# A change to a kernel

A Trainium2 kernel in Tile for eight cores. Each change is traced through the code before it is run; then its result is given, and at the end why.

## The inputs

From the reference program:

~~~python
kernel_name = 'mk_adj_resnorm_d2_adj_256_572df4'
def setup_float32(seed: int = 0):
    np.random.seed(seed)
    _w = jnp.asarray
    def _rec_inputs():
        import jax
        import jax.numpy as jnp
        _gk = jax.random.key(0)
        x = -0.0002928 + 1 * jax.random.normal(jax.random.fold_in(_gk, 1), (16, 1024, 256), jnp.float32)
        _a = jax.random.bernoulli(jax.random.fold_in(_gk, 2), 0.015625, (1024, 1024))
        _a = jnp.logical_or(_a, jnp.swapaxes(_a, -1, -2))
        _a = jnp.logical_or(_a, jnp.eye(1024, dtype=bool))
        _af = _a.astype(jnp.float32)
        _af = _af * jax.random.uniform(jax.random.fold_in(_gk, 3), (1024, 1024), jnp.float32, 0.05, 5.06092)
        adj = _af
        return x, adj
    x, adj = _rec_inputs()
    def _L0_gnn_setup():
        import jax, jax.numpy as jnp
        import numpy as np
        HEADS = 4
        key = jax.random.key(0)
        k1, k2, k3 = jax.random.split(key, 3)
        B, N, C = (16, 1024, 256)
        x = jax.random.normal(k1, (B, N, C), dtype=jnp.float32)
        para = jnp.ones((1, C, 32, 32), dtype=jnp.float32)
        adj = jax.random.normal(k2, (N, N), dtype=jnp.float32)
        kv_w = jax.random.normal(k3, (C, 2 * C), dtype=jnp.float32) * 0.02
        return {'x': x, 'para': para, 'adj': adj, 'kv_w': kv_w}
    _L0_gnn_all = _L0_gnn_setup()
    _L0_gnn_in = {k: v for k, v in _L0_gnn_all.items() if k in ('para', 'kv_w', )}
    del _L0_gnn_all
    def _L1_gnn_setup():
        import jax, jax.numpy as jnp
        import numpy as np
        N = 6890
        B = 32
        IN_DIM = 256
        HID_DIM = 128
        def _make_adj(key):
            a = jax.random.uniform(key, (N, N), dtype=jnp.float32)
            a = (a < 0.001).astype(jnp.float32)
            a = jnp.maximum(a, a.T)
            deg = jnp.sum(a, axis=1, keepdims=True)
            return a / jnp.maximum(deg, 1.0)
        def _graph_conv(x, adj, w_loop, w_neigh, b):
            loop = jnp.einsum('bnd,dh->bnh', x, w_loop)
            neigh = jnp.einsum('nm,bmh->bnh', adj, jnp.einsum('bnd,dh->bnh', x, w_neigh))
            return loop + neigh + b
        key = jax.random.key(0)
        k = jax.random.split(key, 8)
        s1 = 1.0 / np.sqrt(IN_DIM)
        s2 = 1.0 / np.sqrt(HID_DIM)
        return {'x': jax.random.normal(k[0], (B, N, IN_DIM), dtype=jnp.float32), 'adj': _make_adj(k[1]), 'w1_loop': jax.random.normal(k[2], (IN_DIM, HID_DIM), dtype=jnp.float32) * s1, 'w1_neigh': jax.random.normal(k[3], (IN_DIM, HID_DIM), dtype=jnp.float32) * s1, 'b1': jnp.zeros((HID_DIM,), dtype=jnp.float32), 'w2_loop': jax.random.normal(k[4], (HID_DIM, IN_DIM), dtype=jnp.float32) * s2, 'w2_neigh': jax.random.normal(k[5], (HID_DIM, IN_DIM), dtype=jnp.float32) * s2, 'b2': jnp.zeros((IN_DIM,), dtype=jnp.float32)}
    _L1_gnn_all = _L1_gnn_setup()
    _L1_gnn_in = {k: v for k, v in _L1_gnn_all.items() if k in ('w1_loop', 'w1_neigh', 'b1', 'w2_loop', 'w2_neigh', 'b2', )}
    del _L1_gnn_all
    return {
        "x": x,
        "adj": adj,
        "L0_gnn_para": _L0_gnn_in["para"],
        "L0_gnn_kv_w": _L0_gnn_in["kv_w"],
        "L1_gnn_w1_loop": _L1_gnn_in["w1_loop"],
        "L1_gnn_w1_neigh": _L1_gnn_in["w1_neigh"],
        "L1_gnn_b1": _L1_gnn_in["b1"],
        "L1_gnn_w2_loop": _L1_gnn_in["w2_loop"],
        "L1_gnn_w2_neigh": _L1_gnn_in["w2_neigh"],
        "L1_gnn_b2": _L1_gnn_in["b2"],
    }
def setup_inputs():
    return {k: jnp.asarray(v).astype(jnp.bfloat16) for k, v in setup_float32(0).items()}
~~~

## The kernel

This version passes the check below. Parts that the changes do not touch are left out, as marked.

~~~python
import concourse.bass as bass
import concourse.tile as tile
from concourse import mybir
from concourse.libnrt import (
    PhysicalAddress,
    get_dma_mask_from_physical,
    logical_to_physical_core_id,
)
from concourse.masks import make_identity
_N_CORES = 8
F32 = mybir.dt.float32
BF16 = mybir.dt.bfloat16
# ... lines 13 to 15 left out
NB = 2
N = 1024
C = 256
REC_LO = 1e-30
REC_HI = 1e26
def input_shard_spec():
    return {"x": (("core_a", "core_b", "hbm"), None, None)}
# ... lines 23 to 48 stand in the diff
    out = outs[0]
    kscale = (1.0 + 1e-06) / (8.0 + 1e-06)
    from contextlib import ExitStack
# ... lines 52 to 58 stand in the diff
        x_nat = [keep.tile([128, 8, C], BF16, name=f"xn{b}") for b in range(NB)]
        adj_n = keep.tile([128, 8, N], BF16, name="adj_n")
        adjT = keep.tile([128, 8, N], BF16, name="adjT")
        para = const.tile([128, 2, N], BF16, name="para")
        kvw = const.tile([128, 2, 2 * C], BF16, name="kvw")
        w1n = const.tile([128, 2, 128], BF16, name="w1n")
        w1l = const.tile([128, 2, 128], BF16, name="w1l")
        w2n = const.tile([128, C], BF16, name="w2n")
        w2l = const.tile([128, C], BF16, name="w2l")
        b1b = const.tile([128, 1], BF16, name="b1b")
        b1 = const.tile([128, 1], F32, name="b1")
        b2p = const.tile([128, C], BF16, name="b2p")
        ones = const.tile([128, 128], BF16, name="ones")
        ident = const.tile([128, 128], BF16, name="ident")
# ... lines 73 to 82 stand in the diff
        nc.sync.dma_start_transpose(out=xT[1][:], in_=x[1])
        nc.sync.dma_start(out=x_nat[1][:], in_=x[1].rearrange("(t p) c -> p t c", p=128))
        nc.vector.memset(ones[:], 1.0)
        nc.gpsimd.memset(mhalf[:], -0.5)
        make_identity(nc, ident[:])
        nc.sync.dma_start(out=w1n[:], in_=ins["L1_gnn_w1_neigh"][:, :].rearrange("(k p) m -> p k m", p=128))
        nc.sync.dma_start(out=w1l[:], in_=ins["L1_gnn_w1_loop"][:, :].rearrange("(k p) m -> p k m", p=128))
        nc.sync.dma_start(out=w2n[:], in_=ins["L1_gnn_w2_neigh"][:, :])
        nc.sync.dma_start(out=w2l[:], in_=ins["L1_gnn_w2_loop"][:, :])
        nc.sync.dma_start(out=b1b[:], in_=ins["L1_gnn_b1"][:].unsqueeze(1))
        nc.gpsimd.memset(b2p[:], 0.0)
        nc.sync.dma_start(out=b2p[0:1, :], in_=ins["L1_gnn_b2"][:].unsqueeze(0))
        nc.gpsimd.tensor_copy(out=b1[:], in_=b1b[:])
        nc.sync.dma_start_transpose(out=adjT[:], in_=adj[:, :])
        c_bc = [keep.tile([128, 512 if b == 0 else N], F32, name=f"cbc{b}") for b in range(NB)]
        nbias = [keep.tile([128, 8], F32, name=f"nb{b}") for b in range(NB)]
# ... lines 99 to 105 stand in the diff
        wgp = ctx.enter_context(tc.sbuf_pool(name="wgp", bufs=9))
        pp = ctx.enter_context(tc.sbuf_pool(name="pp", bufs=17))
# ... lines 108 to 114 stand in the diff
            if eng == "a":
                nc.scalar.activation(out=out, in_=in_, func=ACT.Copy)
# ... lines 117 to 162 stand in the diff
            if h is None:
                nc.scalar.activation(out=th[:].rearrange("p a m -> p (a m)"), in_=c_bc[b][:], func=ACT.Tanh,
                                     bias=nbias[b][:, u:u + 1], scale=1.0 / 512.0)
                aj = adj_n[:, u, :].rearrange("p (a m) -> p a m", a=2)
            else:
                src = cps[b][:, 0:512] if h == 0 else c_bc[b][:]
                for j in range(2):
                    nc.scalar.activation(out=th[:, j, :], in_=src, func=ACT.Tanh,
                                         bias=nbias[b][:, 2 * u + j:2 * u + j + 1], scale=1.0 / 512.0)
                aj = adj_n[:, 2 * u:2 * u + 2, h * 512:(h + 1) * 512]
            thi = th[:].bitcast(mybir.dt.uint16)
            nc.vector.tensor_scalar(out=thi, in0=thi, scalar1=0x7FFF, scalar2=None, op0=ALU.bitwise_and)
            if sub_eng == "p":
                nc.gpsimd.tensor_scalar(out=th[:], in0=th[:], scalar1=1.0, scalar2=-1.0, op0=ALU.mult, op1=ALU.add)
            else:
                nc.vector.tensor_scalar(out=th[:], in0=th[:], scalar1=1.0, scalar2=None, op0=ALU.subtract)
            g = wgp.tile([128, 2, 512], BF16, name="wgt")
            nc.vector.tensor_tensor(out=g[:], in0=th[:], in1=aj, op=ALU.mult)
            for j in range(2):
                if h is None:
                    wg[b, j, u] = g[:, j, :]
                else:
                    wg[b, h, 2 * u + j] = g[:, j, :]
# ... lines 186 to 220 stand in the diff
                nc.tensor.matmul(s[:, i, :], lhsT=kT[b][i * 64:(i + 1) * 64, pr, mt * 128:(mt + 1) * 128],
                                 rhs=qT[b][i * 64:(i + 1) * 64, pr, h * 512:(h + 1) * 512], start=True, stop=True)
# ... lines 223 to 250 stand in the diff
            mv = l1.tile([128, n, 2], F32, name="mv" + tag, bufs=4)
            rs = l1.tile([128, n], F32, name="rs" + tag, bufs=4)
            for j in range(n):
                nc.vector.bn_stats(out=st[:, j, :], in_=src[:, j0 + j, :])
            for j in range(n):
                nc.vector.bn_aggr(out=mv[:, j, :], in_=st[:, j, :])
            ve = l1.tile([128, n], F32, name="ve" + tag, bufs=4)
            nc.vector.tensor_scalar(out=ve[:], in0=mv[:, :, 1], scalar1=float(eps), scalar2=None, op0=ALU.add)
            nc.gpsimd.tensor_tensor(out=rs[:], in0=ve[:], in1=mhalf[:, 0:n], op=ALU.pow)
            return mv, rs
        y3 = {}
        t1 = {}
        yT = {}
        hT = {}
        uT = {}
        def l1_tiles(b):
            if b not in yT:
                yT[b] = l1.tile([128, 2, N], BF16, name="yT", bufs=2)
                t1[b] = l1.tile([128, 8, 128], BF16, name="t1", bufs=2)
                hT[b] = l1.tile([128, N], BF16, name="h1T", bufs=2)
# ... lines 271 to 297 stand in the diff
                    for k in range(2):
# ... lines 299 to 386 stand in the diff
            cnt = l1.tile([128, 1], F32, name="cnt", bufs=2)
            cb = l1.tile([128, 1], BF16, name="cb", bufs=2)
            ci = l1.tile([128, 1], mybir.dt.int32, name="ci", bufs=2)
            rv = recs[b][:].rearrange("p a c -> p (a c)")
            nc.vector.tensor_scalar(out=ok[:], in0=rv, scalar1=REC_LO, scalar2=None, op0=ALU.is_ge)
            nc.vector.scalar_tensor_tensor(out=ok2[:], in0=rv, scalar=REC_HI, in1=ok[:], op0=ALU.is_le, op1=ALU.mult)
            nc.vector.tensor_reduce(out=cnt[:], in_=ok2[:], op=ALU.add, axis=mybir.AxisListType.X)
# ... lines 394 to 398 left out
        def fallback(b, ci):
            ET = mybir.EngineType
            val = nc.values_load(ci[0:1, 0:1], engines=[ET.PE, ET.Activation, ET.DVE, ET.Pool], min_val=0, max_val=4096)
            with tc.If(val < 4096):
                for h in range(2):
                    fp = l1.tile([128, 4, C], BF16, name="fp", bufs=1)
                    for j in range(4):
# ... lines 406 to 412 stand in the diff
                                                 rhs=kT[b][i * 64:(i + 1) * 64, pr, hh * 512:(hh + 1) * 512],
                                                 start=True, stop=True)
# ... lines 415 to 422 stand in the diff
                                                 accum_out=den[:])
                            nc.vector.reciprocal(out=den[:], in_=den[:])
                            wt = wtile([128, 8, 128], BF16)
                            for mt in range(8):
                                nc.tensor.transpose(wt[:, mt, :], fe[:, mt * 128:(mt + 1) * 128], ident[:])
                            ft = scb[:, N:2 * N].rearrange("p (t c) -> p t c", t=8)
                            nc.vector.tensor_copy(out=ft, in_=wt[:])
                            wo = wtile([128, 64])
                            for mt in range(8):
                                nc.tensor.matmul(wo[:], lhsT=ft[:, mt, :], rhs=vA[b][:, mt, hd, 0:64],
                                                 start=(mt == 0), stop=(mt == 7))
# ... lines 434 to 456 stand in the diff
            state["n"] += 1
            lo, hi = t0 * 128, (t0 + nt) * 128
            sv = stage[:, b, lo * C:hi * C]
            ov = out[:, :, :].rearrange("(r b) n c -> b r n c", b=2)[b]
            nc.sync.dma_start(out=ov[0, lo:hi].rearrange("(t p) c -> p t c", p=128), in_=o[:])
            for arm in tc.SwitchCoreId([mybir.EngineType.Pool], n=256):
                par = arm.node_id_4 & 1
                rank = arm.logical % 8
                base = arm.logical % 128 - rank
                root = logical_to_physical_core_id(base, par, trn_type="TRN2")
                if rank == 0:
                    if not state["entered"]:
                        cc.wait_entry_barrier(synchronizes=[stage[:]])
                    total = 0
                    for r in range(1, 8):
                        ps = logical_to_physical_core_id(base + r, par, trn_type="TRN2")
                        total += get_dma_mask_from_physical(ps, root).bit_count()
                    cc.wait_inc(sem, total, acquire=[sv])
                else:
                    pa = PhysicalAddress.from_phys(root, node_id=arm.node_id_4)
                    cc.remote_dma(sv[rank].rearrange("(t p c) -> p t c", p=128, c=C), o[:], remote_sem=sem,
                                  pid=pa.pnc, routing_id=pa.rid,
                                  dma_engine_mask=get_dma_mask_from_physical(arm.pa.phys, root))
            state["entered"] = True
            with tc.If(pid == 0):
                nc.sync.dma_start(out=ov[1:8, lo:hi].rearrange("r (p f) c -> p r (f c)", p=128),
                                  in_=sv[1:8].rearrange("r (p f) -> p r f", p=128))
# ... lines 484 to 540 stand in the diff
~~~

## The check

Each version is built for the chip and then run in the instruction-level simulator with its race detector on. The run must end, and the outputs must be finite and agree with the reference within bounds. A version can fail by a data race, a semaphore race, a deadlock, NaN or inf, wrong values, a read of memory that it has not written, or a refusal by the build. The simulator fills memory that was never written with NaN and refuses most reads of bytes that still belong to an earlier tile. Tile gives a tile its slot at its first write; tiles of one tag take their slots in the order in which the code first writes them, while other ready work may be reordered; a deadlock over slots is found when the kernel is built.

## Change 1, to the kernel above

~~~diff
--- before.py
+++ after.py
@@ -23,26 +23,43 @@
 class Background:
     def __init__(self):
         self.gens = []
-    def push(self, gen, front=False):
-        if front:
-            self.gens.insert(0, gen)
-        else:
-            self.gens.append(gen)
-    def run(self, budget):
-        spent = 0
-        while self.gens and spent < budget:
-            try:
-                spent += next(self.gens[0])
-            except StopIteration:
-                self.gens.pop(0)
+        self.ready = {}
+        self.t = 0.0
+        self.hold = None
+    def push(self, gen):
+        self.gens.append(gen)
+        self.ready[id(gen)] = self.t
+    def _advance(self, gen):
+        try:
+            kind, ns = next(gen)
+        except StopIteration:
+            self.gens.remove(gen)
+            self.hold = None
+            return
+        if kind != "gap":
+            self.t += ns
+        self.hold = gen if kind == "hold" else None
+        self.ready[id(gen)] = self.t + (ns if kind == "gap" else 0)
+    def fill(self, until):
+        while self.t < until:
+            gen = self.hold or next((g for g in self.gens if self.ready[id(g)] <= self.t), None)
+            if gen is None:
+                return
+            self._advance(gen)
     def finish(self, gen):
         while gen in self.gens:
-            try:
-                next(self.gens[0])
-            except StopIteration:
-                self.gens.pop(0)
+            ready = [g for g in self.gens if self.ready[id(g)] <= self.t]
+            if self.hold:
+                self._advance(self.hold)
+            elif gen in ready:
+                self._advance(gen)
+            elif ready:
+                self._advance(ready[0])
+            else:
+                self.t = min(self.ready[id(g)] for g in self.gens)
     def flush(self):
-        self.run(1e18)
+        while self.gens:
+            self.finish(self.gens[0])
 def kernel(tc: tile.TileContext, ins: dict, outs: list) -> None:
     nc = tc.nc
     x, adj = ins["x"], ins["adj"]
@@ -52,7 +69,9 @@
     with ExitStack() as ctx:
         const = ctx.enter_context(tc.sbuf_pool(name="const", bufs=1))
         keep = ctx.enter_context(tc.sbuf_pool(name="keep", bufs=1))
-        psum = ctx.enter_context(tc.psum_pool(name="psum", bufs=2))
+        psum = ctx.enter_context(tc.psum_pool(name="psum", bufs=3))
+        ctx.enter_context(tc.manual_schedule(engines={mybir.EngineType.PE}))
+        bg = Background()
         pid = nc.sync.partition_id()
         nc.scalar.preload_act_table(ACT.Exp)
         xT = [keep.tile([128, 2, N], BF16, name=f"xT{b}") for b in range(NB)]
@@ -73,10 +92,10 @@
         mhalf = const.tile([128, 8], F32, name="mhalf")
         adj_v = adj[:, :].rearrange("(t p) m -> p t m", p=128)
         nc.sync.dma_start_transpose(out=xT[0][:], in_=x[0])
+        nc.sync.dma_start(out=kvw[:], in_=ins["L0_gnn_kv_w"][:, :].rearrange("(k p) m -> p k m", p=128))
         for t in range(0, 8, 4):
             nc.sync.dma_start(out=adj_n[:, t:t + 4, 0:512], in_=adj_v[:, t:t + 4, 0:512])
         nc.sync.dma_start(out=x_nat[0][:], in_=x[0].rearrange("(t p) c -> p t c", p=128))
-        nc.sync.dma_start(out=kvw[:], in_=ins["L0_gnn_kv_w"][:, :].rearrange("(k p) m -> p k m", p=128))
         pv_ = ins["L0_gnn_para"][:, :, :, :].rearrange("a (k p) h w -> p (a k) (h w)", p=128)
         nc.sync.dma_start(out=para[:], in_=pv_)
         nc.sync.dma_start(out=adj_n[:, :, 512:1024], in_=adj_v[:, :, 512:1024])
@@ -99,7 +118,7 @@
         kT = [keep.tile([128, 2, N], BF16, name=f"kT{b}") for b in range(NB)]
         qT = [keep.tile([128, 2, N], BF16, name=f"qT{b}") for b in range(NB)]
         vA = [keep.tile([128, 8, 4, 65], BF16, name=f"vA{b}") for b in range(NB)]
-        recs = [keep.tile([128, 4, 8], F32, name=f"recs{b}") for b in range(NB)]
+        recs = [keep.tile([128, 8, 4], F32, name=f"recs{b}") for b in range(NB)]
         for b in range(NB):
             nc.gpsimd.memset(vA[b][:, :, :, 64:65], 1.0)
         ph = ctx.enter_context(tc.sbuf_pool(name="ph", bufs=2))
@@ -108,7 +127,7 @@
         l1 = ctx.enter_context(tc.sbuf_pool(name="l1", bufs=1))
         stage = nc.dram_tensor("stage", [8, NB, N * C], BF16)
         def wtile(shape, dt=F32):
-            return psum.tile(shape, dt, tag="w", name="w")
+            return psum.tile(shape, dt, tag="w", name="w", bufs=2)
         def stile(shape):
             return psum.tile(shape, F32, tag="s", name="s")
         def evac(eng, out, in_):
@@ -117,46 +136,48 @@
             else:
                 nc.vector.tensor_copy(out=out, in_=in_)
         cps = {}
-        def cstats(b):
+        def nb_part(b):
             w2 = wtile([128, 8])
             for t in range(8):
                 for k in range(2):
                     nc.tensor.matmul(w2[:, t:t + 1], lhsT=xT[b][:, k, t * 128:(t + 1) * 128], rhs=ones[:, 0:1],
                                      start=(k == 0), stop=(k == 1))
             nc.vector.tensor_scalar(out=nbias[b][:], in0=w2[:], scalar1=-1.0 / 512.0, scalar2=None, op0=ALU.mult)
-            yield 500
-            w = wtile([128, N])
+        def c_part(b, h, w):
+            for k in range(2):
+                nc.tensor.matmul(w, lhsT=ones[:], rhs=xT[b][:, k, h * 512:(h + 1) * 512], start=(k == 0), stop=(k == 1))
+        def cstats(b):
+            nb_part(b)
+            yield "pe", 500
             for h in range(2):
-                for k in range(2):
-                    nc.tensor.matmul(w[:, h * 512:(h + 1) * 512], lhsT=ones[:], rhs=xT[b][:, k, h * 512:(h + 1) * 512],
-                                     start=(k == 0), stop=(k == 1))
-            if b == 0:
-                cps[0] = w
-                nc.vector.tensor_copy(out=c_bc[b][:], in_=w[:, 512:1024])
-            else:
-                nc.vector.tensor_copy(out=c_bc[b][:], in_=w[:])
-            yield 1050
-        def kproj(b, eng, tile_of):
+                w = wtile([128, 512])
+                c_part(b, h, w[:])
+                nc.vector.tensor_copy(out=c_bc[b][:, h * 512:(h + 1) * 512], in_=w[:])
+                yield "pe", 525
+        def k_part(b, kc, h, w):
+            for k in range(2):
+                nc.tensor.matmul(w, lhsT=kvw[:, k, kc * 128:(kc + 1) * 128], rhs=xT[b][:, k, h * 512:(h + 1) * 512],
+                                 start=(k == 0), stop=(k == 1))
+        def v_part(b, t, w):
+            for k in range(2):
+                nc.tensor.matmul(w, lhsT=xT[b][:, k, t * 128:(t + 1) * 128], rhs=kvw[:, k, C:2 * C],
+                                 start=(k == 0), stop=(k == 1))
+        def v_evac(b, t0, t1_, w, eng):
+            evac(eng, vA[b][:, t0:t1_, :, 0:64], w.rearrange("p t (h d) -> p t h d", h=4))
+        def kproj(b):
             for kc in range(2):
-                w = tile_of([128, N])
-                for k in range(2):
-                    for h in range(2):
-                        nc.tensor.matmul(w[:, h * 512:(h + 1) * 512], lhsT=kvw[:, k, kc * 128:(kc + 1) * 128],
-                                         rhs=xT[b][:, k, h * 512:(h + 1) * 512], start=(k == 0), stop=(k == 1))
-                evac(eng, kT[b][:, kc, :], w[:])
-                yield 1050
-        def vproj(b, eng):
-            for g in range(2):
-                w = wtile([128, 4, C])
-                for j in range(4):
-                    t = g * 4 + j
-                    for k in range(2):
-                        nc.tensor.matmul(w[:, j, :], lhsT=xT[b][:, k, t * 128:(t + 1) * 128],
-                                         rhs=kvw[:, k, C:2 * C], start=(k == 0), stop=(k == 1))
-                    if j == 1:
-                        yield 525
-                evac(eng, vA[b][:, g * 4:(g + 1) * 4, :, 0:64], w[:].rearrange("p t (h d) -> p t h d", h=4))
-                yield 525
+                for h in range(2):
+                    w = wtile([128, 512])
+                    k_part(b, kc, h, w[:])
+                    evac("v", kT[b][:, kc, h * 512:(h + 1) * 512], w[:])
+                    yield "pe", 525
+        def vproj(b):
+            for g in range(4):
+                w = wtile([128, 2, C])
+                for j in range(2):
+                    v_part(b, g * 2 + j, w[:, j, :])
+                v_evac(b, g * 2, g * 2 + 2, w[:], "v")
+                yield "pe", 525
         wg = {}
         def wg_unit(b, h, u, sub_eng):
             th = ph.tile([128, 2, 512], F16, name="th", bufs=3)
@@ -186,35 +207,38 @@
         def wg_units(b, h, sub_eng):
             for u in range(8 if h is None else 4):
                 wg_unit(b, h, u, sub_eng)
-                yield 500
+                act(1100)
+                yield "gap", 1500
+        def g_evac(b, h, ct, w):
+            tmp = ph.tile([128, 512], BF16, name="gtmp", bufs=2)
+            nc.vector.tensor_tensor(out=tmp[:], in0=w, in1=para[:, ct, h * 512:(h + 1) * 512], op=ALU.mult)
+            nc.vector.tensor_scalar(out=qT[b][:, ct, h * 512:(h + 1) * 512], in0=tmp[:], scalar1=-1.0, scalar2=0.0,
+                                    op0=ALU.mult, op1=ALU.max)
         def gpart(b, h):
-            w = wtile([128, 2, 512])
+            for ct in range(2):
+                w = wtile([128, 512])
+                for t in range(8):
+                    nc.tensor.matmul(w[:], lhsT=x_nat[b][:, t, ct * 128:(ct + 1) * 128], rhs=wg[b, h, t],
+                                     start=(t == 0), stop=(t == 7))
+                    if t % 2:
+                        yield "hold", 525
+                g_evac(b, h, ct, w[:])
             for t in range(8):
-                g = wg.pop((b, h, t))
-                for ct in range(2):
-                    nc.tensor.matmul(w[:, ct, :], lhsT=x_nat[b][:, t, ct * 128:(ct + 1) * 128], rhs=g,
-                                     start=(t == 0), stop=(t == 7))
-                yield 525
-            tmp = ph.tile([128, 2, 512], BF16, name="gtmp", bufs=1)
-            for ct in range(2):
-                nc.vector.tensor_tensor(out=tmp[:, ct, :], in0=w[:, ct, :], in1=para[:, ct, h * 512:(h + 1) * 512], op=ALU.mult)
-                nc.vector.tensor_scalar(out=qT[b][:, ct, h * 512:(h + 1) * 512], in0=tmp[:, ct, :], scalar1=-1.0, scalar2=0.0,
-                                        op0=ALU.mult, op1=ALU.max)
-            yield 0
-        def interleave(a, b_):
-            done = object()
-            while True:
-                u = next(a, done)
-                v = next(b_, done) if (u is not done) else done
-                if u is done:
-                    break
-                yield (u if u is not done else 0) + (v if v is not done else 0)
-            yield from b_
+                wg.pop((b, h, t))
+            flags.add(("g", b, h))
         def chain(*gens):
             for g in gens:
                 yield from g
+        flags = set()
+        def after(f0, f1, gen):
+            while f0 not in flags or f1 not in flags:
+                yield "gap", 300
+            yield from gen
         pre = {}
         Pt = {}
+        sched = {"act": 0.0, "done": []}
+        def act(ns):
+            sched["act"] = max(sched["act"], bg.t) + ns
         def step(b, h, pr, mt):
             s = stile([128, 2, 512])
             for i in range(2):
@@ -223,28 +247,31 @@
             p = pp.tile([128, 2, 512], BF16, name="p")
             nc.scalar.activation(out=p[:], in_=s[:], func=ACT.Exp, scale=float(kscale))
             Pt[b, h, pr, mt] = p
+            bg.t += 263 if mt % 2 == 0 else 480
+            sched["act"] = max(sched["act"], bg.t + 150) + 904
+            sched["done"].append(sched["act"])
         def pre_tile(b, h):
             if (b, h) not in pre:
                 pre[b, h] = l1.tile([128, 4, C], BF16, name="pre", bufs=2)
             return pre[b, h]
-        def pv_norm(b, h, pr, w, j0, j1):
-            wv = w[:, j0:j1, 0:130].rearrange("p t (h d) -> p t h d", d=65)
-            rec = recs[b][:, h * 2 + pr, j0 * 2:j1 * 2].rearrange("p (t h) -> p t h", h=2)
-            nc.vector.reciprocal(out=rec, in_=wv[:, :, :, 64])
-            nc.vector.tensor_tensor(
-                out=pre_tile(b, h)[:, j0:j1, pr * 128:(pr + 1) * 128].rearrange("p t (h d) -> p t h d", d=64),
-                in0=wv[:, :, :, 0:64], in1=rec.unsqueeze(3).to_broadcast([128, j1 - j0, 2, 64]), op=ALU.mult)
+        def pv_norm(b, h, pr, i, w, j0, j1):
+            rec = recs[b][:, (h * 2 + pr) * 2 + i, j0:j1]
+            nc.vector.reciprocal(out=rec, in_=w[:, j0:j1, 64])
+            c0 = pr * 128 + i * 64
+            nc.vector.tensor_tensor(out=pre_tile(b, h)[:, j0:j1, c0:c0 + 64], in0=w[:, j0:j1, 0:64],
+                                    in1=rec.unsqueeze(2).to_broadcast([128, j1 - j0, 64]), op=ALU.mult)
         def pv(b, h, pr):
-            w = wtile([128, 4, 256])
+            yield "gap", 1300
             ps = [Pt.pop((b, h, pr, mt)) for mt in range(8)]
-            for j in range(4):
-                for i in range(2):
+            for i in range(2):
+                w = wtile([128, 4, 65])
+                for j in range(4):
                     for mt in range(8):
-                        nc.tensor.matmul(w[:, j, i * 65:(i + 1) * 65], lhsT=ps[mt][:, i, j * 128:(j + 1) * 128],
+                        nc.tensor.matmul(w[:, j, :], lhsT=ps[mt][:, i, j * 128:(j + 1) * 128],
                                          rhs=vA[b][:, mt, pr * 2 + i, :], start=(mt == 0), stop=(mt == 7))
-                yield 600
-            pv_norm(b, h, pr, w, 0, 4)
-            yield 0
+                    yield "hold", 290
+                pv_norm(b, h, pr, i, w, 0, 4)
+            flags.add(("pv", b, h, pr))
         def ln_stats(src, j0, j1, eps, tag):
             n = j1 - j0
             st = l1.tile([128, n, 6], F32, name="st" + tag, bufs=4)
@@ -271,27 +298,41 @@
                 uT[b] = l1.tile([128, N], BF16, name="uT", bufs=2)
                 for h in range(2):
                     y3[b, h] = l1.tile([128, 4, C], BF16, name="y3", bufs=4)
-        def l1_front(b, h, p, tail=False):
+        def l1_front(b, h, p=None, tail=False):
             l1_tiles(b)
+            redo = p is not None
+            p = pre_tile(b, h) if p is None else p
             step_ = 2 if tail else 4
+            ys = {}
             for j0 in range(0, 4, step_):
                 j1 = j0 + step_
                 add_eng = nc.vector if tail else nc.gpsimd
                 add_eng.tensor_tensor(out=p[:, j0:j1, :], in0=p[:, j0:j1, :], in1=x_nat[b][:, h * 4 + j0:h * 4 + j1, :],
                                       op=ALU.add)
                 mv, rs = ln_stats(p, j0, j1, 1e-5, "a%d" % step_)
-                y = l1.tile([128, step_, C], BF16, name="y%d" % step_, bufs=2 if tail else 1)
+                if redo:
+                    y = l1.tile([128, 2 * N], BF16, name="scr", bufs=1)[:, 0:N].rearrange("p (t c) -> p t c", t=4)
+                else:
+                    y = l1.tile([128, step_, C], BF16, name="y%d" % step_, bufs=2 if tail else 1)[:]
                 for j in range(step_):
                     nc.vector.tensor_scalar(out=y[:, j, :], in0=p[:, j0 + j, :], scalar1=mv[:, j, 0:1], scalar2=rs[:, j:j + 1],
                                             op0=ALU.subtract, op1=ALU.mult)
+                ys[j0] = y
+            yield "gap", 8000
+            for j0 in range(0, 4, step_):
+                j1 = j0 + step_
+                y = ys[j0]
                 w = wtile([128, 2, step_ * 128], BF16)
                 for ct in range(2):
                     for j in range(step_):
                         nc.tensor.transpose(w[:, ct, j * 128:(j + 1) * 128], y[:, j, ct * 128:(ct + 1) * 128], ident[:])
                 n0 = (h * 4 + j0) * 128
                 evac("a" if tail else "v", yT[b][:, :, n0:n0 + step_ * 128], w[:])
-                nc.gpsimd.tensor_scalar(out=y3[b, h][:, j0:j1, :], in0=y[:], scalar1=3.0, scalar2=0.0, op0=ALU.mult, op1=ALU.add)
-                yield 150 * step_
+                nc.gpsimd.tensor_scalar(out=y3[b, h][:, j0:j1, :], in0=y, scalar1=3.0, scalar2=0.0, op0=ALU.mult, op1=ALU.add)
+                yield "pe", 150 * step_
+            yield "gap", 1500
+            for j0 in range(0, 4, step_):
+                j1 = j0 + step_
                 w = wtile([128, step_, 128])
                 for j in range(step_):
                     t = h * 4 + j0 + j
@@ -299,88 +340,87 @@
                         nc.tensor.matmul(w[:, j, :], lhsT=yT[b][:, k, t * 128:(t + 1) * 128], rhs=w1n[:, k, :],
                                          start=(k == 0), stop=(k == 1))
                 evac("v", t1[b][:, h * 4 + j0:h * 4 + j1, :], w[:])
-                yield 150 * step_
-        h1w = {}
-        def l1_mid_a(b):
-            w = wtile([128, N])
-            h1w[b] = w
-            for h in range(2):
-                for mt in range(4):
-                    nc.tensor.matmul(w[:, h * 512:(h + 1) * 512], lhsT=t1[b][:, mt, :], rhs=adjT[:, mt, h * 512:(h + 1) * 512],
-                                     start=(mt == 0), stop=False)
-                    yield 262
-                if h == 0:
-                    for k in range(2):
-                        nc.tensor.matmul(w[:, 0:512], lhsT=w1l[:, k, :], rhs=yT[b][:, k, 0:512], start=False, stop=False)
-                    yield 525
-        def l1_mid_b(b, tail):
-            w = h1w[b]
-            for h in range(2):
-                if h == 1:
-                    for k in range(2):
-                        nc.tensor.matmul(w[:, 512:1024], lhsT=w1l[:, k, :], rhs=yT[b][:, k, 512:1024], start=False, stop=False)
-                    yield 525
-                for mt in range(4, 8):
-                    nc.tensor.matmul(w[:, h * 512:(h + 1) * 512], lhsT=t1[b][:, mt, :], rhs=adjT[:, mt, h * 512:(h + 1) * 512],
-                                     start=False, stop=(mt == 7))
-                    yield 262
-            hn = l1.tile([128, 8, 128], BF16, name="h1n", bufs=1)
-            for h in range(2):
-                sl = slice(h * 512, (h + 1) * 512)
-                if tail and h == 0:
-                    nc.scalar.activation(out=hT[b][:, sl], in_=w[:, sl], func=ACT.Relu, bias=b1[:, 0:1])
-                else:
-                    nc.vector.tensor_scalar(out=hT[b][:, sl], in0=w[:, sl], scalar1=b1[:, 0:1], scalar2=0.0,
-                                            op0=ALU.add, op1=ALU.max)
-                wt = wtile([128, 4, 128], BF16)
-                for j in range(4):
-                    t = h * 4 + j
-                    nc.tensor.transpose(wt[:, j, :], hT[b][:, t * 128:(t + 1) * 128], ident[:])
-                evac("a" if tail and h else "v", hn[:, h * 4:(h + 1) * 4, :], wt[:])
-                yield 300
-            w = wtile([128, N])
-            for h in range(2):
-                for mt in range(8):
-                    nc.tensor.matmul(w[:, h * 512:(h + 1) * 512], lhsT=hn[:, mt, :], rhs=adjT[:, mt, h * 512:(h + 1) * 512],
-                                     start=(mt == 0), stop=(mt == 7))
-                    yield 262
-                evac("a" if tail else "v", uT[b][:, h * 512:(h + 1) * 512], w[:, h * 512:(h + 1) * 512])
-        zt = {}
-        def z_pre(b, h):
-            w = zt[b, h]
+                yield "pe", 150 * step_
+            flags.add(("front", b, h))
+            yield "gap", 1300
+        def h1_a(b, h, w):
+            for mt in range(4):
+                nc.tensor.matmul(w, lhsT=t1[b][:, mt, :], rhs=adjT[:, mt, h * 512:(h + 1) * 512],
+                                 start=(mt == 0), stop=False)
+                yield "hold", 263
+            if h == 0:
+                for k in range(2):
+                    nc.tensor.matmul(w, lhsT=w1l[:, k, :], rhs=yT[b][:, k, 0:512], start=False, stop=False)
+                yield "hold", 525
+        def h1_b(b, h, w):
+            if h == 1:
+                for k in range(2):
+                    nc.tensor.matmul(w, lhsT=w1l[:, k, :], rhs=yT[b][:, k, 512:1024], start=False, stop=False)
+                yield "hold", 525
+            for mt in range(4, 8):
+                nc.tensor.matmul(w, lhsT=t1[b][:, mt, :], rhs=adjT[:, mt, h * 512:(h + 1) * 512],
+                                 start=False, stop=(mt == 7))
+                yield "hold", 263
+        def h1_relu(b, h, w, eng):
+            sl = slice(h * 512, (h + 1) * 512)
+            if eng == "a":
+                nc.scalar.activation(out=hT[b][:, sl], in_=w, func=ACT.Relu, bias=b1[:, 0:1])
+            else:
+                nc.vector.tensor_scalar(out=hT[b][:, sl], in0=w, scalar1=b1[:, 0:1], scalar2=0.0, op0=ALU.add, op1=ALU.max)
+        hn = {}
+        def h1_tr(b, h, eng):
+            if b not in hn:
+                hn[b] = l1.tile([128, 8, 128], BF16, name="h1n", bufs=2)
+            wt = wtile([128, 4, 128], BF16)
             for j in range(4):
                 t = h * 4 + j
-                if j % 2 == 0:
-                    nc.tensor.matmul(w[:, j:j + 2, :], lhsT=ones[:], rhs=b2p[:].unsqueeze(1).to_broadcast([128, 2, C]),
-                                     start=True, stop=False)
-                nc.tensor.matmul(w[:, j, :], lhsT=hT[b][:, t * 128:(t + 1) * 128], rhs=w2l[:], start=False, stop=False)
-        def l1_back(b, h, tail=False):
-            w = zt[b, h]
-            step_ = 2 if tail else 4
-            for j0 in range(0, 4, step_):
-                j1 = j0 + step_
-                for j in range(j0, j1):
-                    t = h * 4 + j
-                    nc.tensor.matmul(w[:, j, :], lhsT=uT[b][:, t * 128:(t + 1) * 128], rhs=w2n[:], start=False,
-                                     stop=(j % 2 == 1))
-                yield 150 * step_
-                r = l1.tile([128, step_, C], F32, name="r%d" % step_, bufs=2 if tail else 1)
-                nc.vector.scalar_tensor_tensor(out=r[:], in0=w[:, j0:j1, :], scalar=0.0, in1=y3[b, h][:, j0:j1, :],
-                                               op0=ALU.max, op1=ALU.add)
-                mv, rs = ln_stats(r, 0, step_, 4e-5, "b%d" % step_)
-                o = l1.tile([128, step_, C], BF16, name="o%d" % step_, bufs=4 if tail else 2)
+                nc.tensor.transpose(wt[:, j, :], hT[b][:, t * 128:(t + 1) * 128], ident[:])
+            evac(eng, hn[b][:, h * 4:(h + 1) * 4, :], wt[:])
+            yield "pe", 280
+        def u_part(b, h, eng):
+            w = wtile([128, 512])
+            for mt in range(8):
+                nc.tensor.matmul(w[:], lhsT=hn[b][:, mt, :], rhs=adjT[:, mt, h * 512:(h + 1) * 512],
+                                 start=(mt == 0), stop=(mt == 7))
+                yield "hold", 263
+            evac(eng, uT[b][:, h * 512:(h + 1) * 512], w[:])
+        def l1_mid(b):
+            for h in range(2):
+                w = wtile([128, 512])
+                yield from h1_a(b, h, w[:])
+                yield from h1_b(b, h, w[:])
+                h1_relu(b, h, w[:], "v")
+            yield "gap", 1300
+            for h in range(2):
+                yield from h1_tr(b, h, "v")
+            yield "gap", 1300
+            for h in range(2):
+                yield from u_part(b, h, "v")
+        zt = {}
+        def z_pre(b, t, w):
+            nc.tensor.matmul(w, lhsT=ones[:], rhs=b2p[:].unsqueeze(1).to_broadcast([128, 2, C]), start=True, stop=False)
+            for j in range(2):
+                nc.tensor.matmul(w[:, j, :], lhsT=hT[b][:, (t + j) * 128:(t + j + 1) * 128], rhs=w2l[:], start=False, stop=False)
+        def l1_back(b, t, w, tail=False):
+            for j in range(2):
+                nc.tensor.matmul(w[:, j, :], lhsT=uT[b][:, (t + j) * 128:(t + j + 1) * 128], rhs=w2n[:], start=False,
+                                 stop=(j == 1))
+            r = l1.tile([128, 2, C], F32, name="r", bufs=3)
+            nc.vector.scalar_tensor_tensor(out=r[:], in0=w, scalar=0.0, in1=y3[b, t // 4][:, t % 4:t % 4 + 2, :],
+                                           op0=ALU.max, op1=ALU.add)
+            mv, rs = ln_stats(r, 0, 2, 4e-5, "b")
+            o = l1.tile([128, 2, C], BF16, name="o", bufs=4)
+            if tail:
+                nm = l1.tile([128, 2], F32, name="nm", bufs=4)
+                nc.vector.scalar_tensor_tensor(out=nm[:], in0=mv[:, :, 0], scalar=-1.0, in1=rs[:], op0=ALU.mult, op1=ALU.mult)
+            for j in range(2):
                 if tail:
-                    nm = l1.tile([128, step_], F32, name="nm", bufs=4)
-                    nc.vector.scalar_tensor_tensor(out=nm[:], in0=mv[:, :, 0], scalar=-1.0, in1=rs[:], op0=ALU.mult, op1=ALU.mult)
-                for j in range(step_):
-                    if tail:
-                        nc.scalar.activation(out=o[:, j, :], in_=r[:, j, :], func=ACT.Identity, scale=rs[:, j:j + 1],
-                                             bias=nm[:, j:j + 1])
-                    else:
-                        nc.vector.tensor_scalar(out=o[:, j, :], in0=r[:, j, :], scalar1=mv[:, j, 0:1], scalar2=rs[:, j:j + 1],
-                                                op0=ALU.subtract, op1=ALU.mult)
-                send(b, h * 4 + j0, step_, o)
-                yield 0
+                    nc.scalar.activation(out=o[:, j, :], in_=r[:, j, :], func=ACT.Identity, scale=rs[:, j:j + 1],
+                                         bias=nm[:, j:j + 1])
+                else:
+                    nc.vector.tensor_scalar(out=o[:, j, :], in0=r[:, j, :], scalar1=mv[:, j, 0:1], scalar2=rs[:, j:j + 1],
+                                            op0=ALU.subtract, op1=ALU.mult)
+            send(b, t, 2, o)
         def guard(b):
             ok = l1.tile([128, 32], BF16, name="ok", bufs=2)
             ok2 = l1.tile([128, 32], BF16, name="ok2", bufs=2)
@@ -406,7 +446,7 @@
                         for hd in range(4):
                             pr, i = hd // 2, hd % 2
                             n0 = (h * 4 + j) * 128
-                            s = wtile([128, N])
+                            s = stile([128, N])
                             for hh in range(2):
                                 nc.tensor.matmul(s[:, hh * 512:(hh + 1) * 512],
                                                  lhsT=qT[b][i * 64:(i + 1) * 64, pr, n0:n0 + 128],
@@ -415,8 +455,8 @@
                             mx = l1.tile([128, 1], F32, name="fmx", bufs=1)
                             nc.vector.tensor_reduce(out=mx[:], in_=s[:], op=ALU.max, axis=mybir.AxisListType.X)
                             nc.vector.tensor_scalar(out=mx[:], in0=mx[:], scalar1=-float(kscale), scalar2=None, op0=ALU.mult)
-                            scr = l1.tile([128, 4, C], F32, name="r4", bufs=1)
-                            scb = scr[:].rearrange("p a c -> p (a c)").bitcast(BF16)
+                            scr = l1.tile([128, 2 * N], BF16, name="scr", bufs=1)
+                            scb = scr[:]
                             fe = scb[:, 0:N]
                             den = l1.tile([128, 1], F32, name="fden", bufs=1)
                             nc.scalar.activation(out=fe, in_=s[:], func=ACT.Exp, scale=float(kscale), bias=mx[:, 0:1],
@@ -434,23 +474,19 @@
                             nc.vector.tensor_scalar(out=fp[:, j, hd * 64:(hd + 1) * 64], in0=wo[:], scalar1=den[:, 0:1],
                                                     scalar2=None, op0=ALU.mult)
                     drain(l1_front(b, h, fp))
-                drain(l1_mid_a(b))
-                drain(l1_mid_b(b, False))
-                if (b, 0) in zt:
-                    for h in range(2):
-                        z_pre(b, h)
+                drain(l1_mid(b))
         def l1_rest(b):
-            yield from l1_mid_a(b)
-            yield from l1_mid_b(b, False)
+            yield from l1_mid(b)
             ci = guard(b)
-            yield 50
+            yield "gap", 2500
             fallback(b, ci)
-            for h in range(2):
-                zt[b, h] = wtile([128, 4, C])
-                z_pre(b, h)
-                yield 1200
-                yield from l1_back(b, h)
-        cc = ctx.enter_context(tc.collective(replica_groups=[list(range(8))], shared_outs=[stage[:]], sems=6))
+            for t in range(0, 8, 2):
+                w = wtile([128, 2, C])
+                z_pre(b, t, w[:])
+                yield "hold", 525
+                l1_back(b, t, w[:])
+                yield "pe", 263
+        cc = ctx.enter_context(tc.collective(replica_groups=[list(range(8))], shared_outs=[stage[:]], sems=8))
         state = {"entered": False, "n": 0}
         def send(b, t0, nt, o):
             sem = cc.sems[state["n"]]
@@ -484,57 +520,98 @@
         def drain(g):
             for _ in g:
                 pass
-        bg = Background()
+        junk = const.tile([128, 512], BF16, name="junk")
+        nc.vector.memset(junk[:], 1.0)
         wm = stile([128, N])
-        for i in range(9):
-            nc.tensor.matmul(wm[:, 0:128], lhsT=ones[:], rhs=ones[:], start=True, stop=True)
-        drain(cstats(0))
-        drain(interleave(wg_units(0, 0, "v"), kproj(0, "a", stile)))
-        drain(gpart(0, 0))
-        gA = chain(interleave(vproj(0, "v"), wg_units(0, 1, "v")), gpart(0, 1))
-        gB = chain(cstats(1), interleave(wg_units(1, None, "p"), chain(kproj(1, "v", wtile), vproj(1, "v"))), gpart(1, 0))
-        gC = gpart(1, 1)
+        def warm(n):
+            for _ in range(n):
+                nc.tensor.matmul(wm[:, 0:256], lhsT=junk[:, 0:128], rhs=junk[:, 0:256], start=True, stop=True)
+        warm(15)
+        wc = stile([128, N])
+        cps[0] = wc
+        c_part(0, 0, wc[:, 0:512])
+        nb_part(0)
+        c_part(0, 1, wc[:, 512:1024])
+        warm(4)
+        nc.vector.tensor_copy(out=c_bc[0][:], in_=wc[:, 512:1024])
+        wk = [None, None]
+        for kc in range(2):
+            wk[kc] = stile([128, N])
+            for h in range(2):
+                k_part(0, kc, h, wk[kc][:, h * 512:(h + 1) * 512])
+        for u in range(4):
+            wg_unit(0, 0, u, "v")
+        for kc in range(2):
+            evac("a", kT[0][:, kc, :], wk[kc][:])
+        wgs = [wtile([128, 512]) for _ in range(2)]
+        wv = [None, None]
+        for u in range(4):
+            for t in (2 * u, 2 * u + 1):
+                for ct in range(2):
+                    nc.tensor.matmul(wgs[ct][:], lhsT=x_nat[0][:, t, ct * 128:(ct + 1) * 128], rhs=wg[0, 0, t],
+                                     start=(t == 0), stop=(t == 7))
+            if u == 3:
+                break
+            if u >= 1:
+                wv[u - 1] = stile([128, 4, C])
+                for j in range(4):
+                    v_part(0, (u - 1) * 4 + j, wv[u - 1][:, j, :])
+        for ct in range(2):
+            g_evac(0, 0, ct, wgs[ct][:])
+        for g in range(2):
+            v_evac(0, g * 4, g * 4 + 4, wv[g][:], "a")
+        gA = chain(wg_units(0, 1, "v"), gpart(0, 1))
+        gB = chain(cstats(1), wg_units(1, None, "p"), gpart(1, 0))
+        gB2 = chain(kproj(1), vproj(1))
+        gC = after(("g", 1, 0), ("g", 1, 0), gpart(1, 1))
         bg.push(gA)
-        need = {(0, 1, 0): gA, (1, 0, 0): gB, (1, 1, 0): gC}
+        need = {(0, 1, 0): [gA], (1, 0, 0): [gB, gB2], (1, 1, 0): [gC]}
         order = [(b, h, pr) for b in range(NB) for h in range(2) for pr in range(2)]
         last = order[-1]
         for (b, h, pr) in order:
-            if (b, h, pr) in need:
-                bg.finish(need[b, h, pr])
-            if (b, h, pr) == last:
-                bg.flush()
+            for g in need.get((b, h, pr), []):
+                bg.finish(g)
             for mt in range(8):
                 step(b, h, pr, mt)
-                bg.run(950)
+                if mt % 2:
+                    bg.fill(max(sched["done"][-2], bg.t + 1500))
             if (b, h, pr) != last:
                 bg.push(pv(b, h, pr))
             if (b, h, pr) == (0, 0, 0):
                 bg.push(gB)
+                bg.push(gB2)
             if pr == 1 and (b, h) != (1, 1):
-                bg.push(l1_front(b, h, pre_tile(b, h)))
+                bg.push(after(("pv", b, h, 0), ("pv", b, h, 1), l1_front(b, h, None)))
             if (b, h, pr) == (0, 1, 1):
                 bg.push(gC)
-                bg.push(l1_rest(0))
-            if (b, h, pr) == (1, 0, 1):
-                bg.push(l1_mid_a(1))
+                bg.push(after(("front", 0, 0), ("front", 0, 1), l1_rest(0)))
         bg.flush()
         b, h, pr = last
-        w = wtile([128, 4, 256])
         ps = [Pt.pop((b, h, pr, mt)) for mt in range(8)]
+        wl = [wtile([128, 4, 65]) for _ in range(2)]
         for mt in range(8):
-            for j in range(4):
-                for i in range(2):
-                    nc.tensor.matmul(w[:, j, i * 65:(i + 1) * 65], lhsT=ps[mt][:, i, j * 128:(j + 1) * 128],
-                                     rhs=vA[b][:, mt, pr * 2 + i, :], start=(mt == 0 and i == 0 and j % 2 == 0),
-                                     stop=(mt == 7 and i == 1 and j % 2 == 1))
+            for i in range(2):
+                for j in range(4):
+                    nc.tensor.matmul(wl[i][:, j, :], lhsT=ps[mt][:, i, j * 128:(j + 1) * 128],
+                                     rhs=vA[b][:, mt, pr * 2 + i, :], start=(mt == 0 and j == 0), stop=(mt == 7 and j == 3))
         for j0 in (0, 2):
-            pv_norm(b, h, pr, w, j0, j0 + 2)
-        drain(l1_front(1, 1, pre_tile(1, 1), tail=True))
+            for i in range(2):
+                pv_norm(b, h, pr, i, wl[i], j0, j0 + 2)
+        wh = stile([128, N])
+        for h in range(2):
+            drain(h1_a(1, h, wh[:, h * 512:(h + 1) * 512]))
+        drain(l1_front(1, 1, None, tail=True))
+        for h in range(2):
+            drain(h1_b(1, h, wh[:, h * 512:(h + 1) * 512]))
+            h1_relu(1, h, wh[:, h * 512:(h + 1) * 512], "va"[h])
         ci = guard(1)
-        drain(l1_mid_b(1, True))
-        for h in range(2):
-            zt[1, h] = stile([128, 4, C])
-            z_pre(1, h)
+        drain(h1_tr(1, 0, "v"))
+        drain(h1_tr(1, 1, "a"))
+        drain(u_part(1, 0, "a"))
+        drain(u_part(1, 1, "a"))
         fallback(1, ci)
-        drain(l1_back(1, 0, tail=True))
-        drain(l1_back(1, 1, tail=True))
+        zs = [stile([128, 4, C]) for _ in range(2)]
+        for t in range(0, 8, 2):
+            z_pre(1, t, zs[t // 4][:, t % 4:t % 4 + 2, :])
+        for t in range(0, 8, 2):
+            l1_back(1, t, zs[t // 4][:, t % 4:t % 4 + 2, :], tail=True)
~~~

### Trace

1. Hunks in order.
- `Background`: `run(budget)` becomes virtual time `t`, with `ready`, `hold`, `fill`, `finish`.
- `psum`: bufs 2 to 3, tag "w" bufs=2; PE gets `manual_schedule`.
- kvw DMA moves earlier; `recs` becomes [128, 8, 4].
- cstats, kproj, vproj and gpart are split into one-bank w tiles; gtmp is [128,512] with bufs=2.
- `after`/`flags`; step adds timing; pv uses one w tile per `i`.
- l1_front is split round a gap, with y kept in `ys` and "scr" used on redo.
- h1_a/h1_b/h1_tr/u_part; h1n bufs=2; z_pre and l1_back work on two rows; tags r, o and "b" change.
- fallback uses stile and scr; sems goes from 6 to 8.
- Prologue, main loop and tail are rewritten, with a new junk tile.

2. PSUM space. Tag s: `[128, N]` F32 is 4096 B, 2 banks, times 3 = 6. Tag w must stay within one bank: `[128, 512]` is 2048 B, `[128, 2, C]` 2048, `[128, 4, 65]` 1040, `[128, 2, step_*128]` BF16 2048, `[128, 8, 128]` BF16 2048. Two more banks make 8, an exact fit.

3. SBUF, in bytes with 32 B padding.
- const: 4096+2048+2048+512+512+96, plus junk 1024 = 10336.
- keep: 49152+6144+64+16384+8320+256 = 80320.
- ph 6144+2048 = 8192; wgp 18432; pp 34816. Running: 152096.
- l1: pre 4096, yT 8192, t1, hT and uT 12288, y3 8192, y4 2048, y2 2048, h1n 4096, r 6144, scr 4096, o 4096, fp 2048 = 57344.
- Small tiles: a4 768, a2 640, b 640, nm 128, guard 448, fmx/fden 64 = 2688.

The total is 212128 against about 212,800. The old version comes to 256 B less (junk +1024, b4 stats −768; the h1n, r, scr and o changes cancel). It fits by about 700 B, a thin margin; lines 394 to 398 are not printed.

4. Prologue slots of s, if they are released in the order of first writes: wm A, wc B, wk0 C, wk1 A, wv0 B, wv1 C. wk1 needs wm released; its last access is `warm(4)`, earlier on PE. wv0 then needs wc released: `cps[0][:, 0:512]` is read by ACT in four wg_units and the other half by the DVE copy, neither needing later PE work. wv1 then needs the ACT evacuation of wk0, whose matmuls are done. The loop: u=0 issues t 0,1; u=1 adds wv[0], u=2 adds wv[1], u=3 breaks. `wgs` holds both w slots open; nb_part's w2 was already read by DVE. No cycle.

5. Names before reads. junk is memset before `warm(15)`. `c_bc[0]` has 512 columns and gets `wc[:, 512:1024]`; `cstats` runs only for b=1, where c_bc is N wide. qT and kT for group (0,0) are written in the prologue; vA[0] by v_evac. gA, gB+gB2 and gC are finished before groups (0,1), (1,0) and (1,1). guard views recs as 32 values: index `(h*2+pr)*2+i` runs 0..7 by 4, all filled. guard(0) lies behind both front flags, each behind two pv flags; guard(1) follows the last pv_norm.

6. Accumulation flags. In the last pv, `start=(mt == 0 and j == 0)` clears the bank once; j=1..3 then overwrite through clear bits, as the Trainium skill's PSUM page describes for first_mm on only the first matmul in the bank. wl[0] and wl[1] are different banks. Bg pv finishes each j group before the next start, so clearing bits destroys no data. z_pre starts over all 512 columns, then accumulates; zs at t%4 = 0 or 2 is a full bank each. wh's halves are two banks, so h1_a's open groups survive l1_front.

7. Can two generators leave w tiles open together? All multi-yield users of w yield "hold", and both `fill` and `finish` advance `self.hold` first. gpart's last hold is followed by g_evac before any other yield. l1_front evacuates before yielding "pe". At most the holder's tile is pending.

8. Could PE order deadlock over p (17 slots)? The matmul of step n needs exp n−3, which needs p tile n−20 released. So pv of group g−2 must precede step 4 of group g. Each pair fills at least 1500 when work is ready, 6000 a group. Early trip: pv(0) gaps 1300, then runs its 2320 inside group 1. Middle: gB2 has at most 4200 before pv(1), which still fits by group 3's first half. Late: gC's 4200 follows pv(3), which ends in group 4; front(0,1) then gaps 8000, so pv(4) runs before l1_rest. pv(5) has six fills, about 9000, against front 1200, h1 5258 and itself 2320, and l1_rest's gaps let it in. The largest n, 63, needs tile 43, group 5. No cycle on this count.

9. wgt, 9 slots: units 0..3 (0,0), 4..7 (0,1), 8..15 (1,None). Unit 13 needs tile 4 released, hence gpart(0,1) before gpart(1,0) on PE. gA is first in the list and finished at group 2; gB still has eight 1500 gaps to pass. Holds.

10. y4, bufs=1, is kept across the 8000 gap. Front(0,1)'s y waits for front(0,0)'s transposes, which depend on nothing of the second and stand earlier on PE. pre with bufs=2 releases once y is written, so pv(6) waits only for front(0,1). Tail y2 has two slots for two pieces.

11. fallback is a unit; does it wait on a tile released only after it? If front(1,0) holds y4, an If that wrote y4 would be stuck. The redo branch takes "scr", whose earlier users are inside the If. w is free (the preceding yield is a gap) and the s tiles need only exps whose pvs stand earlier. `hn[b]` already exists. z_pre now follows fallback, so the removed `zt` redo is unneeded.

12. Sends: four for b=0 and four for b=1, `cc.sems[0..7]`, matching sems=8, so no semaphore is reused. Each uses nt=2 with o `[128, 2, C]`, the shape the tail sent before; `acquire=[sv]` covers that slice. Whether the builder grants eight is not printed.

13. Operands: recs and pv_norm take one PSUM input on DVE; gpsimd touches only SBUF (y, p, ve). `y` is an AP in all branches. z_pre writes 512 fp32, one bank.

14. Weighing: no certain fault appears. The riskiest access is the y tile held across the gap with fallback in between, closed by `name="scr", bufs=1)[:, 0:N]`; the residual risks are the margin of about 700 B and slot cycles through the fixed PE order. The forecast is a pass.

Verdict before the run: it passes the check (chance of passing: 80 in 100).

### Result

The version passed the check.

## Why change 1 passed

A near version deadlocked:

~~~text
concourse.bass_interp.DeadlockException: Deadlock detected!
Tile y4_2030 (needed by I-1533, BassTileConditionalBlock from kernel.py::438) is waiting for a slot of tag 'y4' (without tag= or offset=, a tile's tag is its name) of pool 'l1' (bufs=1); all of that tag's slots are held by y4_1424.
If the tiles on a line above must be live at the same time, raise bufs= for their tag or give some of them another tag.
Core 0, ins I-2635, InstMatmult from kernel.py::397 deadlocked waiting for instruction I-1533, BassTileConditionalBlock from kernel.py::438 to start in instruction I-2635
[cut]
~~~

From that version to this one:

~~~diff
--- before.py
+++ after.py
@@ -299,6 +299,7 @@
                 for h in range(2):
                     y3[b, h] = l1.tile([128, 4, C], BF16, name="y3", bufs=4)
-        def l1_front(b, h, p, tail=False):
+        def l1_front(b, h, p=None, tail=False):
             l1_tiles(b)
+            redo = p is not None
             p = pre_tile(b, h) if p is None else p
             step_ = 2 if tail else 4
@@ -310,5 +311,8 @@
                                       op=ALU.add)
                 mv, rs = ln_stats(p, j0, j1, 1e-5, "a%d" % step_)
-                y = l1.tile([128, step_, C], BF16, name="y%d" % step_, bufs=2 if tail else 1)
+                if redo:
+                    y = l1.tile([128, 2 * N], BF16, name="scr", bufs=1)[:, 0:N].rearrange("p (t c) -> p t c", t=4)
+                else:
+                    y = l1.tile([128, step_, C], BF16, name="y%d" % step_, bufs=2 if tail else 1)[:]
                 for j in range(step_):
                     nc.vector.tensor_scalar(out=y[:, j, :], in0=p[:, j0 + j, :], scalar1=mv[:, j, 0:1], scalar2=rs[:, j:j + 1],
@@ -325,5 +329,5 @@
                 n0 = (h * 4 + j0) * 128
                 evac("a" if tail else "v", yT[b][:, :, n0:n0 + step_ * 128], w[:])
-                nc.gpsimd.tensor_scalar(out=y3[b, h][:, j0:j1, :], in0=y[:], scalar1=3.0, scalar2=0.0, op0=ALU.mult, op1=ALU.add)
+                nc.gpsimd.tensor_scalar(out=y3[b, h][:, j0:j1, :], in0=y, scalar1=3.0, scalar2=0.0, op0=ALU.mult, op1=ALU.add)
                 yield "pe", 150 * step_
             yield "gap", 1500
~~~

The weakest place is `fallback(0, ci)` inside `l1_rest(0)`. `l1_front` now writes `y`, yields `"gap", 8000`, and only then issues the transposes. PE is under `manual_schedule`, so `bg` can place `fallback` in that gap. Tag `y4` has one slot, and it stays held until the transposes and the `y3` copy have read it.

In the near version the redo `l1_front(b, h, fp)` took `y4` as well. Its message says `y4_2030`, needed by the conditional block I-1533, waits for the slot held by `y4_1424`, and that matmul I-2635 waits for I-1533. The holder is likely the `y` of `l1_front(1, 0)`. I-2635 is likely the first `z_pre` matmul after `fallback`. The holder's transposes would stand later in the fixed PE order, so neither side can move.

The passing version sets `redo = p is not None` and gives the redo `name="scr", bufs=1)[:, 0:N]`. All users of `scr` lie inside the Ifs, so for that tile the block waits for nothing that follows it on PE. The deciding rule, that a conditional block needs its tile's slot before it starts, comes from the message. Tile found this while building, so no program reached a chip.

The trace in hindsight. Step 11 decided it: it asked whether the If waits on a tile released only after it, and closed the question with "scr". Step 10 had set out the long hold of `y4`. Recounted and agreeing: 8 PSUM banks, 212128 of about 212,800 B, n−20 for the p slots, 4200 for gB2, 8778 against 9000 before pv(5) is due, wgt unit 13 on tile 4, and eight sends on eight semaphores. The pass settles the margin of about 700 B, the grant of eight semaphores and the slot order of p. Step 8 rested on estimated fill times, and step 3 left lines 394 to 398 open.

To carry over. When a generator holds a one-slot tile across a yield and an engine whose order is fixed by hand still has to read it, check each conditional block with work on that engine that can be issued in that gap: none of its tiles may share a tag with the held one.
